# A change to a kernel

A Trainium2 kernel in raw Bass for eight cores. Each change is traced through the code before it is run; then its result is given, and at the end why.

## The inputs

From the reference program:

~~~python
kernel_name = 'mk_prb_d1_jaxref_1024_4d715f'
def setup_inputs(seed: int = 0):
    np.random.seed(seed)
    _w = jnp.asarray
    def _L0_attn_setup():
        import jax, jax.numpy as jnp
        import numpy as np
        NUM_HEADS = 16
        EPS = 1e-05
        key = jax.random.key(seed)
        ks = jax.random.split(key, 9)
        B, S, D = (2, 2048, 1024)
        s = 1.0 / np.sqrt(D)
        return {'x': jax.random.normal(ks[0], (B, S, D), dtype=jnp.float32), 'Wq': jax.random.uniform(ks[1], (D, D), jnp.float32, -s, s), 'bq': jax.random.uniform(ks[2], (D,), jnp.float32, -s, s), 'Wk': jax.random.uniform(ks[3], (D, D), jnp.float32, -s, s), 'bk': jax.random.uniform(ks[4], (D,), jnp.float32, -s, s), 'Wv': jax.random.uniform(ks[5], (D, D), jnp.float32, -s, s), 'bv': jax.random.uniform(ks[6], (D,), jnp.float32, -s, s), 'Wo': jax.random.uniform(ks[7], (D, D), jnp.float32, -s, s), 'bo': jax.random.uniform(ks[8], (D,), jnp.float32, -s, s)}
    _L0_attn_in = _L0_attn_setup()
    def _L0_ffn_setup():
        import jax, jax.numpy as jnp
        import numpy as np
        LN_EPS = 1e-12
        key = jax.random.key(seed)
        ks = jax.random.split(key, 8)
        B, S, H, I, E = (4, 2048, 1024, 4096, 8)
        sH = 1.0 / np.sqrt(H)
        sI = 1.0 / np.sqrt(I)
        return {'hidden_states': jax.random.normal(ks[0], (B, S, H), dtype=jnp.float32), 'Wr': jax.random.uniform(ks[1], (E, H), jnp.float32, -sH, sH), 'W1': jax.random.uniform(ks[2], (E, H, I), jnp.float32, -sH, sH), 'b1': jax.random.uniform(ks[3], (E, I), jnp.float32, -sH, sH), 'Wo': jax.random.uniform(ks[4], (I, H), jnp.float32, -sI, sI), 'bo': jax.random.uniform(ks[5], (H,), jnp.float32, -sI, sI), 'gamma': jnp.ones((H,), jnp.float32), 'beta': jnp.zeros((H,), jnp.float32)}
    _L0_ffn_in = _L0_ffn_setup()
    _d = {
        "L0_attn_x": _L0_attn_in["x"],
        "L0_attn_Wq": _L0_attn_in["Wq"],
        "L0_attn_bq": _L0_attn_in["bq"],
        "L0_attn_Wk": _L0_attn_in["Wk"],
        "L0_attn_bk": _L0_attn_in["bk"],
        "L0_attn_Wv": _L0_attn_in["Wv"],
        "L0_attn_bv": _L0_attn_in["bv"],
        "L0_attn_Wo": _L0_attn_in["Wo"],
        "L0_attn_bo": _L0_attn_in["bo"],
        "L0_ffn_Wr": _L0_ffn_in["Wr"],
        "L0_ffn_W1": _L0_ffn_in["W1"],
        "L0_ffn_b1": _L0_ffn_in["b1"],
        "L0_ffn_Wo": _L0_ffn_in["Wo"],
        "L0_ffn_bo": _L0_ffn_in["bo"],
        "L0_ffn_gamma": _L0_ffn_in["gamma"],
        "L0_ffn_beta": _L0_ffn_in["beta"],
    }
    _x0 = _d["L0_attn_x"]
    _d["L0_attn_x"] = jax.random.normal(jax.random.fold_in(jax.random.key(seed), 1), (4, 4096, 1024), dtype=_x0.dtype)
    del _x0
    return _d
~~~

## The kernel

This version passes the check below. Parts that the changes do not touch are left out, as marked.

~~~python
import numpy as np
import ml_dtypes
from contextlib import ExitStack
import concourse.bass as bass
import concourse.mybir as mybir
from concourse.bass_utils import run_bass_kernel_spmd
F32 = mybir.dt.float32
BF16 = mybir.dt.bfloat16
I32 = mybir.dt.int32
AF = mybir.ActivationFunctionType
ALU = mybir.AluOpType
AX = mybir.AxisListType.X
BF = ml_dtypes.bfloat16
D = 1024
S = 4096
T = 2048
NE = 8
NP = 8
CAP = 288
NSLOT = NE * CAP
NBLK = NSLOT // 128
NPASS = 8
XR = 864
HR = 768
EPS1 = 1e-5
EPS3 = 1e-12
def groups_first():
    out = []
    for k in range(4):
        out.append([("Q", k), ("K", k), ("K", 4 + k), ("V", k), ("NQ", k), ("NK", k),
                    ("V", 4 + k), ("NK", 4 + k)])
    return out
def groups_fill(g):
    out = [("Q", i) for i in range(4)] + [("K", i) for i in range(8)]
    out += [("V", 0), ("V", 1)] + [("NQ", i) for i in range(4)] + [("V", 2), ("V", 3)]
    out += [("NK", i) for i in range(4)] + [("V", 4), ("V", 5)]
    out += [("NK", i) for i in range(4, 8)] + [("V", 6), ("V", 7)]
    if g == 1:
        out.append(("RT", 0))
    return out
def n_units(kind):
    return 8 if kind in ("Q", "K", "V") else 1
def base_of(g):
    return 32 * g + (1 if g >= 2 else 0)
def index_of(g):
    seq = [x for blk in groups_first() for x in blk] if g == 0 else groups_fill(g)
    return {key: base_of(g) + i for i, key in enumerate(seq)}
def n_parts(kind):
    return {"V": 4, "RT": 2}.get(kind, 1)
def n_steps(kind):
    return {"Q": 8, "K": 8, "V": 2}.get(kind, 1)
# ... lines 52 to 56 left out
        kind = two[0][0]
# ... lines 58 to 61 left out
    def spread(rate):
        plan, at, credit = [[] for _ in range(128)], 0, 0.0
        for n in range(124):
            credit = min(credit + rate, 3.0)
            if at < len(runs) and runs[at] is None:
                at += 1
                continue
            while at < len(runs) and runs[at] and credit >= 1 and len(plan[n]) < 2:
                if plan[n] and plan[n][-1][:3] != runs[at][:3]:
                    break
                plan[n].append(runs[at])
                at += 1
                credit -= 1
        return plan, at >= len(runs) - 1
    rate = 1.0
    while not spread(rate)[1]:
        rate += 0.01
    return spread(rate)[0]
def build():
    nc = bass.Bass("TRN2", target_bir_lowering=False)
    x_h = nc.dram_tensor("xseq", [S, D], F32, kind="ExternalInput").ap()
    wq_h = nc.dram_tensor("wq_c", [NP, 128, 1024], F32, kind="ExternalInput").ap()
    wk_h = nc.dram_tensor("wk_c", [NP, 128, 1024], F32, kind="ExternalInput").ap()
    wv_h = nc.dram_tensor("wv_c", [NP, 128, 1024], F32, kind="ExternalInput").ap()
    wo_h = nc.dram_tensor("wo_c", [128, 8 * 1024], F32, kind="ExternalInput").ap()
    sm_h = nc.dram_tensor("small_c", [128, 344], F32, kind="ExternalInput").ap()
    w1_h = nc.dram_tensor("w1_c", [NE * 16, 128, 2048], F32, kind="ExternalInput").ap()
    wo2_h = nc.dram_tensor("wo2_c", [16, 128, 2048], F32, kind="ExternalInput").ap()
    bo_h = nc.dram_tensor("bo_b", [128, D], F32, kind="ExternalInput").ap()
    bo2_h = nc.dram_tensor("bo2_b", [128, D], F32, kind="ExternalInput").ap()
    ga_h = nc.dram_tensor("ga_b", [128, D], F32, kind="ExternalInput").ap()
    be_h = nc.dram_tensor("be_b", [128, D], F32, kind="ExternalInput").ap()
    y_h = nc.dram_tensor("y", [T, D], F32, kind="ExternalOutput").ap()
    xn_scr = nc.dram_tensor("xn_scr", [T, D], BF16, kind="Internal").ap()
    xb_scr = nc.dram_tensor("xb_scr", [T, D], F32, kind="Internal").ap()
    res_scr = nc.dram_tensor("res_scr", [T, D], F32, kind="Internal").ap()
    w1bf = nc.dram_tensor("w1bf", [NE * 16, 128, 2048], BF16, kind="Internal").ap()
    wo2bf = nc.dram_tensor("wo2bf", [16, 128, 2048], BF16, kind="Internal").ap()
    cf = np.zeros((128, 145), dtype=np.float32)
    cf[:, 0:128] = np.eye(128)
    cf[:, 128:136] = 8.0 - np.arange(8)
    cf[:, 136:144] = CAP * np.arange(8) - 1.0
    cf[:, 144] = np.arange(128)
    iota_c = nc.inline_tensor(np.ascontiguousarray(np.broadcast_to(np.arange(128, dtype=np.float32), (128, 128))),
                              name="iota_c").ap()
    cf_c = nc.inline_tensor(cf, name="cf_c").ap()
    cb = np.zeros((128, 384), dtype=BF)
    cb[:, 0:128] = np.eye(128)
    cb[:64, 128:192] = 1
    cb[64:, 192:256] = 1
    cb[:, 256:384] = np.triu(np.ones((128, 128)))
    cb_c = nc.inline_tensor(cb, name="cb_c").ap()
    ctx = ExitStack()
    with ctx:
        E = ctx.enter_context
        def sb(stack, name, cols, dt):
            return stack.enter_context(nc.sbuf_tensor(name, [128, cols], dt))
        constf = sb(ctx, "constf", 145, F32)
        constb = sb(ctx, "constb", 384, BF16)
        small = sb(ctx, "small", 344, F32)
        idf, w8, ecol = constf[:, 0:128], constf[:, 128:136], constf[:, 136:144]
        iota, rowid = constf[:, 0:128], constf[:, 144:145]
        idb, bones, up = constb[:, 0:128], constb[:, 128:256], constb[:, 256:384]
        wrt, b1s = small[:, 0:64], small[:, 64:320]
        bqs, bks, bvs = small[:, 320:328], small[:, 328:336], small[:, 336:344]
        epsA = sb(ctx, "epsA", 1, F32)
        epsC = sb(ctx, "epsC", 1, F32)
        bn = [sb(ctx, f"bn{j}", 12, F32) for j in range(2)]
        mv = [sb(ctx, f"mv{j}", 2, F32) for j in range(2)]
        sd = [sb(ctx, f"sd{j}", 1, F32) for j in range(2)]
        rs = [sb(ctx, f"rs{j}", 1, F32) for j in range(2)]
        nmr = [sb(ctx, f"nmr{j}", 1, F32) for j in range(2)]
        nta = sb(ctx, "nta", 1, F32)
        ntb = sb(ctx, "ntb", 1, F32)
        mx = sb(ctx, "mx", 12, F32)
        mq = sb(ctx, "mq", 1, F32)
        mk = sb(ctx, "mk", 1, F32)
        msw = sb(ctx, "msw", 1, F32)
        msi = sb(ctx, "msi", 1, I32)
        negm = [sb(ctx, f"negm{j}", 1, F32) for j in range(2)]
        srow = sb(ctx, "srow", 16, F32)
        sblk = sb(ctx, "sblk", 16, F32)
        npi = sb(ctx, "npi", 1, I32)
        idxg = sb(ctx, "idxg", NBLK, I32)
        idxs = sb(ctx, "idxs", NBLK, I32)
        st_x = ExitStack()
        xnT = sb(st_x, "xnT", 8 * S, BF16)
        st_x.close()
        wo2 = sb(ctx, "wo2", 32 * 1024, BF16)
        st_a = ExitStack()
        O_u = sb(st_a, "O_u", 16 * 1024, BF16)
        wo = sb(st_a, "wo", 8 * 1024, BF16)
        st_a.close()
        st_a = ExitStack()
        xtf = [sb(st_a, f"xtf{j}", D, F32) for j in range(2)]
        st_a.close()
        st_a = ExitStack()
        xe = [sb(st_a, f"xe{j}", D, BF16) for j in range(4)]
        xeT = sb(st_a, "xeT", 7168, BF16)
        xb = [sb(st_a, f"xb{j}", D, F32) for j in range(2)]
        rb = [sb(st_a, f"rb{j}", D, F32) for j in range(2)]
        gas = sb(st_a, "gas", D, F32)
        bes = sb(st_a, "bes", D, F32)
        st_a.close()
        st_a = ExitStack()
        oneR2 = sb(st_a, "oneR2", 2048, BF16)
        oneB2 = sb(st_a, "oneB2", 16 * 54, BF16)
        lsum2 = sb(st_a, "lsum2", 54, F32)
        ltok2 = sb(st_a, "ltok2", 18, F32)
        lout2 = sb(st_a, "lout2", 18, F32)
        st_a.close()
        E(nc.sbuf_tensor("ow_region", [128, 24 * 1024], BF16))
        st_w = ExitStack()
        stA = sb(st_w, "stA", 512, F32)
        stB = sb(st_w, "stB", 512, F32)
        sums = sb(st_w, "sums", 512, F32)
        rec = sb(st_w, "rec", 512, F32)
        ones = sb(st_w, "ones", 128, BF16)
        smask = sb(st_w, "smask", 128, F32)
        lg = sb(st_w, "lg", 128, F32)
        lm = sb(st_w, "lm", 16, F32)
        eq = sb(st_w, "eq", 128, F32)
        oh = sb(st_w, "oh", 128, BF16)
        pc = sb(st_w, "pc", 256, F32)
        cum = sb(st_w, "cum", 128, F32)
        rk = sb(st_w, "rk", 128, F32)
        rsel = sb(st_w, "rsel", 16, F32)
        dsel = sb(st_w, "dsel", 16, F32)
        cmx = sb(st_w, "cmx", 1, F32)
        cnp = sb(st_w, "cnp", 1, F32)
        st_w.close()
        st_w = ExitStack()
        sb(st_w, "upto_rec", 2048, F32)
        oneR = sb(st_w, "oneR", 2048, BF16)
        oneB = sb(st_w, "oneB", 16 * 54, BF16)
        lsum = sb(st_w, "lsum", 54, F32)
        ltok = sb(st_w, "ltok", 18, F32)
        lout = sb(st_w, "lout", 18, F32)
        st_w.close()
        w1r = [sb(ctx, f"w1r{j}", 2048, BF16) for j in range(4)]
        st_b = ExitStack()
        KT = [None, None]
        QT = [None, None]
        V = [None, None]
# ... lines 206 to 214 left out
        P = [sb(st_c, f"P{j}", 1024, BF16) for j in range(6)]
# ... lines 216 to 236 left out
        def ps(stack, name, cols, dt):
            return stack.enter_context(nc.psum_tensor(name, [128, cols], dt))
# ... lines 239 to 241 left out
        fb = [ps(pa, f"fb{j}", 512, F32) for j in range(2)]
        pa.close()
        pa = ExitStack()
        tp1 = [ps(pa, f"tp1_{j}", 1024, F32) for j in range(2)]
        pb = ps(pa, "pb", 1024, BF16)
        lgp = ps(pa, "lgp", 512, F32)
        pa.close()
        pa = ExitStack()
        yp = [ps(pa, f"yp{j}", 1024, F32) for j in range(2)]
        zp = [ps(pa, f"zp{j}", 512, F32) for j in range(2)]
        xp = [ps(pa, f"xp{j}", 1024, BF16) for j in range(2)]
        pa.close()
        def sem(name):
            return E(nc.semaphore(name))
        s_cst = sem("s_cst")
        s_bos = sem("s_bos")
        s_ms = sem("s_ms")
        s_xl = [sem(f"s_xl{j}") for j in range(4)]
        s_st = sem("s_st")
        s_sq = sem("s_sq")
        s_nm = sem("s_nm")
        s_tr = sem("s_tr")
        s_xf = sem("s_xf")
        s_xo = sem("s_xo")
        s_xp = sem("s_xp")
        s_rt = sem("s_rt")
        s_nr = sem("s_nr")
        s_xns = [sem(f"s_xns{j}") for j in range(2)]
        s_xbs = [sem(f"s_xbs{j}") for j in range(2)]
        s_w = [sem(f"s_w{j}") for j in range(2)]
        s_F = sem("s_F")
        s_E = sem("s_E")
        s_E0 = sem("s_E0")
        s_sqr = sem("s_sqr")
        s_ng = sem("s_ng")
        s_S = sem("s_S")
        s_P = sem("s_P")
        s_X = sem("s_X")
        s_H = sem("s_H")
        s_V = sem("s_V")
        s_cp = sem("s_cp")
        s_O = sem("s_O")
        s_d = sem("s_d")
        s_lg = sem("s_lg")
        s_oh = sem("s_oh")
        s_dst = sem("s_dst")
        s_io = sem("s_io")
        s_li = sem("s_li")
        s_lp = sem("s_lp")
        s_wo = sem("s_wo")
        s_w1c = [sem(f"s_w1c{j}") for j in range(4)]
# ... lines 293 to 350 left out
        def squares_upto(g, key):
            kind, i = key
            if g == 0:
                return 3 * (i % 4) + (1 if kind == "NQ" else 2 if i < 4 else 3)
            return 12 + 3 * (g - 1) + (1 if kind == "NQ" else 2 if i < 4 else 3)
        def square_slot(g, key):
            kind, i = key
            if g == 0:
                return 0 if kind == "NQ" else 1 if i < 4 else 2
            return i % 4
        def blocks_of_step(e):
            lo = (CAP * (e - 1)) // 128 if e >= 1 else 0
            return list(range(lo, CAP * e // 128)) if e >= 1 else []
        def loads_of_step(e):
            if e + 1 >= NE:
                return []
            lo = -(-CAP * (e + 1) // 128)
            return list(range(lo, -(-CAP * (e + 2) // 128)))
# ... lines 369 to 377 left out
        def sp_ffn_weights(sy):
            for k in range(NE * 16):
                if k >= 8:
                    sy.wait_ge(f_Z, 2 * (k - 8) + 2)
                sy.dma_start(out=w1r[k % 8][:, :], in_=w1bf[k]).then_inc(f_w[k % 8], 16)
        def meet(eng):
            eng.sem_inc(b_in, 1)
            eng.wait_ge(b_go, 1)
            eng.sem_inc(b_out, 1)
        @block.sync
        def _(sy):
            for i in range(32):
                row = (i // 2) * 128 + (T if i % 2 else 0)
                if i >= 4:
                    sy.wait_ge(s_nm, i - 3)
                sy.dma_start(out=xt[i % 4][:, :], in_=x_h[row:row + 128, :]).then_inc(s_xl[i % 4], 16)
            sy.wait_ge(s_tr, 32)
            sy.dma_start(out=iota, in_=iota_c[:, :]).then_inc(s_io, 16)
            sy.wait_ge(s_dst, 1)
            n = sy.value_load(npi[0:1, 0:1])
            sy.wait_ge(s_F, n_groups)
            sy.dma_start(out=bos[:, :], in_=bo_h[:, :]).then_inc(s_bos, 16)
            sy.wait_ge(s_wo2c, 16 * 16)
            for c in range(16):
                sy.wait_ge(s_P, 128 * (NP - 1) + 6 * c + 1)
                sy.dma_start(out=wo2[:, c * 2048:(c + 1) * 2048], in_=wo2bf[c]).then_inc(s_wo2, 16)
            sy.wait_ge(s_O, 32)
            sy.wait_ge(f_ix, 1)
            for j in range(4):
                sy.wait_ge(s_w1c[j], 16 * 32)
            for k in range(4):
                sy.dma_start(out=w1r[k][:, :], in_=w1bf[k]).then_inc(f_w[k], 16)
            for tt in range(16):
                sy.wait_ge(s_oa, tt + 1)
                grp = 0 if tt < 5 else 1 if tt < 12 else 2
                sy.dma_start(out=res_scr[tt * 128:(tt + 1) * 128, :], in_=rt[tt][:, :]).then_inc(s_rs[grp], 16)
                if tt == 8:
                    sy.wait_ge(s_rs[0], 16 * 5)
                    for k in range(4, 8):
                        sy.dma_start(out=w1r[k][:, :], in_=w1bf[k]).then_inc(f_w[k], 16)
                    sy.dma_start(out=bo2s[:, :], in_=bo2_h[:, :]).then_inc(s_gb, 16)
            sy.wait_ge(s_op, 16)
            sy.dma_start(out=gas[:, :], in_=ga_h[:, :]).then_inc(s_gb, 16)
            sy.dma_start(out=bes[:, :], in_=be_h[:, :]).then_inc(s_gb, 16)
            for k in range(8, NE * 16):
                sy.wait_ge(f_Z, 2 * (k - 8) + 2)
                sy.dma_start(out=w1r[k % 8][:, :], in_=w1bf[k]).then_inc(f_w[k % 8], 16)
            with sy.If(n > 1):
                with sy.Fori(1, n) as _p:
                    meet(sy)
                    sp_ffn_weights(sy)
        def gp_gather_xe(ge, b):
            if b >= 4:
                ge.wait_ge(f_T, b - 3)
            ge.indirect_dma_start(
                out=xe[b % 4][:, :], out_offset=None, in_=xn_scr[:, :],
                in_offset=bass.IndirectOffsetOnAxis(idxg[:, b:b + 1], 0)).then_inc(f_g[b % 4], 16)
# ... lines 435 to 446 left out
        def gp_beta(ge, b):
            ge.wait_ge(f_xb[b % 2], 16 * (b // 2 + 1))
            ge.tensor_tensor(out=xb[b % 2][:, :], in0=xb[b % 2][:, :], in1=bo2s[:, :],
                             op=ALU.add).then_inc(f_b2, 1)
            ge.wait_ge(f_rb[b % 2], 16 * (b // 2 + 1))
            ge.wait_ge(f_xg[b % 2], 16 * (b // 2 + 1))
            ge.tensor_tensor(out=rb[b % 2][:, :], in0=rb[b % 2][:, :], in1=xg[b % 2][:, :],
                             op=ALU.add).then_inc(f_xa, 1)
            ge.wait_ge(f_xa, b + 1)
            ge.tensor_tensor(out=rb[b % 2][:, :], in0=rb[b % 2][:, :], in1=bes[:, :],
                             op=ALU.add).then_inc(f_be, 1)
        def gp_scatter(ge, b):
            ge.wait_ge(f_o, b + 1)
            ge.indirect_dma_start(
                out=y_h[:, :], out_offset=bass.IndirectOffsetOnAxis(idxs[:, b:b + 1], 0),
                in_=xb[b % 2][:, :], in_offset=None,
                bounds_check=T - 1, oob_is_err=False).then_inc(f_sc[b % 2], 16)
# ... lines 464 to 489 left out
        def _(ge):
            def load_w(g):
                ge.dma_start(out=wqkv[g % 2][:, 0:1024], in_=wq_h[g]).then_inc(s_w[g % 2], 16)
                ge.dma_start(out=wqkv[g % 2][:, 1024:2048], in_=wk_h[g]).then_inc(s_w[g % 2], 16)
                ge.dma_start(out=wqkv[g % 2][:, 2048:3072], in_=wv_h[g]).then_inc(s_w[g % 2], 16)
# ... lines 495 to 508 left out
            def cast_w1(k):
                if k >= 4:
                    ge.wait_ge(s_w1c[k % 4], 16 * (k // 4))
                ge.dma_start(out=w1bf[k], in_=w1_h[k]).then_inc(s_w1c[k % 4], 16)
            for g in range(NP):
# ... lines 514 to 516 left out
                for c in range(18):
# ... lines 518 to 523 left out
                    if g == 2 and c % 4 == 3:
                        if c == 3:
                            ge.wait_ge(s_xbs[0], 16 * 8)
                            ge.wait_ge(s_xbs[1], 16 * 8)
                            ge.wait_ge(s_rt, 16)
                        lo = 2048 * (c // 4)
                        ge.dma_start(out=wo[:, lo:lo + 2048], in_=wo_h[:, lo:lo + 2048]).then_inc(s_wo, 16)
# ... lines 531 to 535 left out
            for b in range(4):
                gp_gather_xe(ge, b)
            gp_ffn(ge, True)
            with ge.If(n > 1):
                with ge.Fori(1, n) as _p:
# ... lines 541 to 557 left out
        def te_block_in(te, b):
            te.wait_ge(f_g[b % 4], 16 * (b // 4 + 1))
            if b >= 2:
                te.wait_ge(f_X, b - 1)
            for kc in range(8):
                ins = te.transpose(xp[b % 2][:, kc * 128:(kc + 1) * 128],
                                   xe[b % 4][:, kc * 128:(kc + 1) * 128], idb[:, :])
            ins.then_inc(f_T, 1)
        def te_hidden(te, e, ic):
# ... lines 567 to 574 left out
            lo = (e * CAP) % XR
            for kc in range(8):
                ins = te.matmul(zp[z % 2][:, 0:CAP],
                                w1r[k % 8][:, kc * 256 + (ic % 2) * 128:kc * 256 + (ic % 2 + 1) * 128],
                                xeT[:, kc * XR + lo:kc * XR + lo + CAP],
                                start=(kc == 0), stop=(kc == 7))
            ins.then_inc(f_Z, 1)
        def te_out(te, b, ic):
# ... lines 583 to 618 left out
        def _(te):
            def unit(key, u):
# ... lines 621 to 634 left out
                elif kind == "V":
                    j = u // 2
                    for kc in range((u % 2) * 4, (u % 2) * 4 + 4):
                        tok = (4 * i + j) * 128
                        ins = te.matmul(bank[:, j * 128:(j + 1) * 128],
                                        xnT[:, kc * S + tok:kc * S + tok + 128],
                                        w[:, 2048 + kc * 128:2048 + (kc + 1) * 128],
                                        start=(kc == 0), stop=(kc == 7))
                else:
                    te.wait_ge(s_sqr, squares_upto(0, key))
                    sl = square_slot(0, key)
                    ins = te.matmul(bank[:, :], bones[:, :], sqq[:, sl * 512:(sl + 1) * 512],
                                    start=True, stop=True)
                if u == n_units(kind) - 1:
                    ins.then_inc(s_F, 1)
# ... lines 650 to 666 left out
                        r1 = r0 + 64
                        if kind in ("Q", "K"):
                            off = (0 if kind == "Q" else 1024) + u * 128
                            ins = te.matmul(fb[b][:, :], w[r0:r1, off:off + 128],
                                            xnT[r0:r1, u * S + i * 512:u * S + (i + 1) * 512],
                                            start=(phase == 0 and u == 0), stop=(phase == 1 and last))
                        elif kind == "V":
                            tok = (4 * i + part) * 128
                            ins = te.matmul(fb[b][:, part * 128:(part + 1) * 128],
                                            xnT[r0:r1, k * S + tok:k * S + tok + 128],
                                            w[r0:r1, 2048 + k * 128:2048 + (k + 1) * 128],
                                            start=(phase == 0 and k == 0), stop=(phase == 1 and k == 7))
                        elif kind == "RT":
                            m = ones if part else up
                            ins = te.matmul(fb[b][:, part * 128:(part + 1) * 128], m[r0:r1, :], oh[r0:r1, :],
                                            start=(phase == 0), stop=(phase == 1))
                        else:
                            sl = square_slot(g, (kind, i))
                            ins = te.matmul(fb[b][:, :], bones[r0:r1, :], sqq[r0:r1, sl * 512:(sl + 1) * 512],
                                            start=(phase == 0), stop=(phase == 1))
                        if last and phase == 1 and part == n_parts(kind) - 1 and (kind != "V" or k == 7):
                            ins.then_inc(s_F, 1)
                if last and phase == 0:
                    ins.then_inc(s_H, 1)
                    halves[0] += 1
            te.wait_ge(s_cst, 16 * 3)
            first = groups_first()
            for i in range(36):
                a = i - 1
                if 0 <= a < 32:
                    te.wait_ge(s_nm, a + 1)
                    t = a // 2
                    if a % 2 == 0:
                        if t >= 2:
                            te.wait_ge(s_xf, t - 1)
                        for kc in range(8):
                            ins = te.transpose(tp1[t % 2][:, kc * 128:(kc + 1) * 128],
                                               xnf[t % 2][:, kc * 128:(kc + 1) * 128], idf[:, :])
                    else:
                        if t >= 1:
                            te.wait_ge(s_xp, t)
                        for kc in range(8):
                            ins = te.transpose(pb[:, kc * 128:(kc + 1) * 128],
                                               xnb[t % 2][:, kc * 128:(kc + 1) * 128], idb[:, :])
                    ins.then_inc(s_tr, 1)
                r = i - 3
                if 0 <= r < 32 and r % 2 == 0:
                    t = r // 2
                    te.wait_ge(s_xf, t + 1)
                    for kc in range(8):
                        ins = te.matmul(lgp[:, t * 8:(t + 1) * 8],
                                        xtf[t % 2][:, kc * 128:(kc + 1) * 128],
                                        wrt[:, kc * 8:(kc + 1) * 8], start=(kc == 0), stop=(kc == 7))
                    ins.then_inc(s_rt, 1)
                if i >= 10:
                    k = (i - 10) // 8
                    if k < 3:
                        todo = first[k][(i - 10) % 8:(i - 10) % 8 + 1]
                        at_first = (i - 10) % 8 == 0
                    else:
                        todo = first[3] if i == 35 else []
                        at_first = i == 35
                    if at_first:
                        te.wait_ge(s_w[0], 48)
                        te.wait_ge(s_xo, 4 * k + 4)
                        te.wait_ge(s_xp, 4 * k + 4)
                    for key in todo:
                        for u in range(n_units(key[0])):
                            unit(key, u)
            seen = [-1]
            def copied(f):
                if f > seen[0]:
                    if f in out_ve:
                        te.wait_ge(s_E, out_ve[f])
                    else:
                        te.wait_ge(s_E0, out_se[f])
                    seen[0] = f
            def scores(n):
                g, r = divmod(n, 128)
# ... lines 746 to 750 left out
                for h in range(2):
                    ins = te.matmul(sc[n % 2][:, h * 512:(h + 1) * 512],
                                    KT[g % 2][h * 64:(h + 1) * 64, c * 128:(c + 1) * 128],
                                    QT[g % 2][h * 64:(h + 1) * 64, qt * 512:(qt + 1) * 512],
                                    start=True, stop=True)
                ins.then_inc(s_S, 1)
            def values(n, rows, h, x):
                c = n % 32
                lo = rows * 64
                first = rows == 0 if h == x else rows == 1
                return te.matmul(acc[h][:, :],
                                 V[(n // 128) % 2][lo:lo + 64, c * 192 + h * 64:c * 192 + h * 64 + 128],
                                 P[n % 6][lo:lo + 64, h * 512:(h + 1) * 512],
                                 start=(c == 0 and first), stop=(c == 31 and not first))
# ... lines 765 to 779 left out
            for p in range(513):
# ... lines 781 to 790 left out
                if a >= 0:
                    te.wait_ge(s_P, a + 2)
                    copied(idx[a // 128][("V", (a % 32) // 4)])
                    if a == 0:
                        te.wait_ge(s_lg, 1)
                    if a % 32 == 0 and a > 0:
                        for two, part, phase, u in plan[0]:
# ... lines 798 to 838 left out
            te.wait_ge(s_wo2, 16 * 16)
            te_ffn(te, True)
            with te.If(n > 1):
                with te.Fori(1, n) as _p:
# ... lines 843 to 851 left out
        def se_block_in(se, b):
            se.wait_ge(f_T, b + 1)
            view = xeT[:, 0:8 * XR].rearrange("p (k r) -> p k r", r=XR)
            src = xp[b % 2][:, :].rearrange("p (k r) -> p k r", r=128)
            lo = (b * 128) % XR
            n = min(128, XR - lo)
            if n < 128:
                se.activation(out=view[:, :, 0:128 - n], in_=src[:, :, n:128], func=AF.Copy)
            se.activation(out=view[:, :, lo:lo + n], in_=src[:, :, 0:n], func=AF.Copy).then_inc(f_X, 1)
        def se_gelu(se, e, ic):
            z = e * 32 + ic
            se.wait_ge(f_Z, z + 1)
            lo = (e * CAP) % HR
            n = min(CAP, HR - lo)
            bias = b1s[:, ic * 8 + e:ic * 8 + e + 1]
            if n < CAP:
                se.activation(out=hT[:, ic * HR:ic * HR + CAP - n], in_=zp[z % 2][:, n:CAP],
                              func=AF.Gelu, bias=bias)
            se.activation(out=hT[:, ic * HR + lo:ic * HR + lo + n], in_=zp[z % 2][:, 0:n],
                          func=AF.Gelu, bias=bias).then_inc(f_G, 1)
        def se_ffn(se, first):
            for e in range(NE):
                ins_b = loads_of_step(e)
                for ic in range(32):
                    if first and e == 0 and ic == 0:
                        se.wait_ge(s_rs[0], 16 * 5)
                        se.wait_ge(s_rs[1], 16 * 7)
                    if first and e == 0 and ic == 13:
                        se.wait_ge(s_rs[2], 16 * 4)
                    se_gelu(se, e, ic)
                    if ic % 8 == 4 and ic // 8 >= 1 and ic // 8 - 1 < len(ins_b):
                        se_block_in(se, ins_b[ic // 8 - 1])
            for k in range(3):
                j = (NBLK - 3 + k) % 2
                se.wait_ge(f_vs, k + 1)
                se.activation(out=sd[j][:, :], in_=mv[j][:, 1:2], func=AF.Sqrt,
                              bias=epsC[:, :]).then_inc(f_sq, 1)
        @block.scalar
        def _(se):
            for dst, src in [(constf, cf_c), (constb, cb_c), (small, sm_h)]:
                se.dma_start(out=dst[:, :], in_=src[:, :]).then_inc(s_cst, 16)
            xview = xnT[:, :].rearrange("p (k r) -> p k r", r=S)
            first = groups_first()
            def project(key):
                kind, i = key
                if kind not in ("Q", "K"):
                    return
                f = idx[0][key]
                dst, bias = (QT[0], bqs[:, 0:1]) if kind == "Q" else (KT[0], bks[:, 0:1])
                slot = 0 if kind == "Q" else 1 if i < 4 else 2
                se.wait_ge(s_F, f + 1)
                if i % 4 >= 1:
                    se.wait_ge(s_F, idx[0][{0: ("NQ", i - 1), 1: ("NK", i - 1), 2: ("NK", i - 1)}[slot]] + 1)
                se.activation(out=sqq[:, slot * 512:(slot + 1) * 512], in_=fb[f % 2][:, :],
                              func=AF.Square, bias=bias).then_inc(s_sqr, 1)
                se.activation(out=dst[:, i * 512:(i + 1) * 512], in_=fb[f % 2][:, :],
                              func=AF.Identity, bias=bias).then_inc(s_E0, 1)
            for i in range(36):
                a = i - 1
                if 0 <= a < 32:
                    t = a // 2
                    se.wait_ge(s_nr, a + 1)
                    if t >= 2:
                        se.wait_ge(s_tr, a - 3)
                        if a % 2 == 0:
                            se.wait_ge(s_xns[t % 2], 16 * (t // 2))
                            se.wait_ge(s_xbs[t % 2], 16 * (t // 2))
                    dst = xnf[t % 2] if a % 2 == 0 else xnb[t % 2]
                    se.activation(out=dst[:, :], in_=xt[a % 4][:, :], func=AF.Identity,
                                  bias=nmr[a % 2][:, :], scale=rs[a % 2][:, :]).then_inc(s_nm, 1)
                if i < 32:
# ... lines 923 to 953 left out
            def o_apply(tt):
                se.wait_ge(s_or, tt + 1)
                se.activation(out=rt[tt][:, :], in_=rt[tt][:, :], func=AF.Identity,
                              bias=nmr[tt % 2][:, :], scale=rs[tt % 2][:, :]).then_inc(s_oa, 1)
# ... lines 958 to 970 left out
            n = se.value_load(npi[0:1, 0:1])
            se_ffn(se, True)
            with se.If(n > 1):
                with se.Fori(1, n) as _p:
# ... lines 975 to 978 left out
        def ve_onehot(ve, link, R, B):
            for tt in range(16):
                ve.tensor_scalar(out=R[:, tt * 128:(tt + 1) * 128], in0=iota, scalar1=srow[:, tt:tt + 1],
                                 scalar2=None, op0=ALU.is_equal)
            b4 = B[:, :].rearrange("p (t k b) -> p t k b", k=3, b=NBLK)
            link(ve.tensor_tensor(out=b4[:, :, 0, :], in0=sblk[:, :].unsqueeze(2).to_broadcast([128, 16, NBLK]),
                                  in1=iota[:, 0:NBLK].unsqueeze(1).to_broadcast([128, 16, NBLK]),
                                  op=ALU.is_equal))
            ve.tensor_scalar(out=b4[:, :, 1, :], in0=b4[:, :, 0, :], scalar1=rowid, scalar2=None, op0=ALU.mult)
            return ve.tensor_tensor(out=b4[:, :, 2, :], in0=b4[:, :, 0, :],
                                    in1=iota[:, 0:16].unsqueeze(2).to_broadcast([128, 16, NBLK]), op=ALU.mult)
        def ve_lists(ve, link, total, tok, out):
            link(ve.scalar_tensor_tensor(out=tok[:, :], in0=total[:, 36:54], scalar=128.0, in1=total[:, 18:36],
                                         op0=ALU.mult, op1=ALU.add))
            link(ve.scalar_tensor_tensor(out=out[:, :], in0=total[:, 0:18], scalar=-float(T), in1=tok[:, :],
                                         op0=ALU.mult, op1=ALU.add))
            link(ve.tensor_scalar(out=idxs[:, :], in0=out[:, :], scalar1=float(T), scalar2=None, op0=ALU.add))
            ve.tensor_copy(out=idxg[:, :], in_=tok[:, :]).then_inc(f_ix, 1)
# ... lines 997 to 1039 left out
        def _(ve):
            chain = [0]
            def link(ins):
                ins.then_inc(s_d, 1)
                chain[0] += 1
                ve.wait_ge(s_d, chain[0])
            def copy_out(g, key):
# ... lines 1047 to 1050 left out
                if kind == "Q":
                    ve.tensor_scalar(out=QT[g % 2][:, i * 512:(i + 1) * 512], in0=bank[:, :],
                                     scalar1=bqs[:, g:g + 1], scalar2=None, op0=ALU.add).then_inc(s_E, 1)
                elif kind == "K":
                    ve.tensor_scalar(out=KT[g % 2][:, i * 512:(i + 1) * 512], in0=bank[:, :],
                                     scalar1=bks[:, g:g + 1], scalar2=None, op0=ALU.add).then_inc(s_E, 1)
                elif kind == "V":
                    ve.tensor_copy(
# ... lines 1059 to 1061 left out
                elif kind == "RT":
                    ve.tensor_copy(out=pc[:, :], in_=bank[:, 0:256]).then_inc(s_E, 1)
                else:
                    col = i if kind == "NQ" else 4 + i
                    ve.reduce_max(out=mx[:, col:col + 1], in_=bank[:, :], axis=AX).then_inc(s_E, 1)
            def square(src, lo, hi, slot):
                ve.tensor_tensor(out=sqq[:, slot * 512:slot * 512 + hi - lo], in0=src[:, lo:hi],
                                 in1=src[:, lo:hi], op=ALU.mult).then_inc(s_sqr, 1)
            def bound(g):
                f = max(idx[g][("NK", 7)], idx[g][("NQ", 3)])
                ve.wait_ge(s_E, out_ve[f])
                ve.reduce_max(out=mq[:, :], in_=mx[:, 0:4], axis=AX)
                link(ve.reduce_max(out=mk[:, :], in_=mx[:, 4:12], axis=AX))
                link(ve.tensor_tensor(out=mq[:, :], in0=mq[:, :], in1=mk[:, :], op=ALU.mult))
                ve.tensor_copy(out=msw[0:64, :], in_=mq[64:128, :])
                link(ve.tensor_copy(out=msw[64:128, :], in_=mq[0:64, :]))
                link(ve.tensor_tensor(out=mq[:, :], in0=mq[:, :], in1=msw[:, :], op=ALU.max))
                link(ve.tensor_scalar(out=msi[:, :], in0=mq[:, :].bitcast(I32), scalar1=0.5,
                                      scalar2=532487669.0, op0=ALU.mult, op1=ALU.add))
                if g >= 2:
                    ve.wait_ge(s_P, 128 * (g - 1))
                ve.tensor_scalar(out=negm[g % 2][:, :], in0=msi[:, :].bitcast(F32), scalar1=-0.13125,
                                 scalar2=None, op0=ALU.mult).then_inc(s_ng, 1)
            ve.memset(epsA[:, :], EPS1)
            ve.memset(epsC[:, :], EPS3)
            ve.wait_ge(s_cst, 16 * 3)
            first = groups_first()
            def prologue(key):
                if key[0] not in ("Q", "K"):
                    copy_out(0, key)
            for i in range(36):
                a = i - 1
                if 0 <= a < 32:
                    ve.wait_ge(s_sq, a + 1)
                    if a >= 2:
                        ve.wait_ge(s_nm, a - 1)
                    link(ve.reciprocal(out=rs[a % 2][:, :], in_=sd[a % 2][:, :]))
                    ve.scalar_tensor_tensor(out=nmr[a % 2][:, :], in0=mv[a % 2][:, 0:1], scalar=-1.0,
                                            in1=rs[a % 2][:, :], op0=ALU.mult,
                                            op1=ALU.mult).then_inc(s_nr, 1)
                if i < 32:
                    ve.wait_ge(s_xl[i % 4], 16 * (i // 4 + 1))
                    if i >= 2:
                        ve.wait_ge(s_nr, i - 1)
                    ve.bn_stats(out=bn[i % 2][:, 0:6], in_=xt[i % 4][:, 0:512])
                    link(ve.bn_stats(out=bn[i % 2][:, 6:12], in_=xt[i % 4][:, 512:1024]))
                    ve.bn_aggr(out=mv[i % 2][:, :],
                               in_=bn[i % 2][:, :].rearrange("p (c s) -> p c s", s=6)).then_inc(s_st, 1)
                a = i - 2
                if 0 <= a < 32 and a % 2 == 0:
                    t = a // 2
                    ve.wait_ge(s_tr, a + 1)
                    if t >= 2:
                        ve.wait_ge(s_rt, t - 1)
                        ve.wait_ge(s_xo, t - 1)
                    ve.tensor_copy(out=xtf[t % 2][:, :], in_=tp1[t % 2][:, :]).then_inc(s_xf, 1)
                if 11 <= i < 35:
                    prologue(first[(i - 11) // 8][(i - 11) % 8])
            ve.wait_ge(s_rt, 16)
            ve.tensor_copy(out=lg[:, :], in_=lgp[:, 0:128]).then_inc(s_lg, 1)
            for key in first[3]:
                prologue(key)
                if key == ("NK", 7):
                    bound(0)
            def choose():
                v3 = lg[:, :].rearrange("p (t e) -> p t e", e=8)
                e3 = eq[:, :].rearrange("p (t e) -> p t e", e=8)
                ve.wait_ge(s_lg, 1)
                link(ve.tensor_reduce(out=lm[:, :], in_=v3, axis=AX, op=ALU.max))
                link(ve.tensor_tensor(out=e3, in0=v3, in1=lm[:, :].unsqueeze(2).to_broadcast([128, 16, 8]),
                                      op=ALU.is_equal))
                link(ve.tensor_tensor(out=e3, in0=e3, in1=w8[:, :].unsqueeze(1).to_broadcast([128, 16, 8]),
                                      op=ALU.mult))
                link(ve.tensor_reduce(out=lm[:, :], in_=e3, axis=AX, op=ALU.max))
                ve.tensor_tensor(out=oh[:, :].rearrange("p (e t) -> p t e", t=16), in0=e3,
                                 in1=lm[:, :].unsqueeze(2).to_broadcast([128, 16, 8]),
                                 op=ALU.is_equal).then_inc(s_oh, 1)
            def slots():
                f = idx[1][("RT", 0)]
                ve.wait_ge(s_E, out_ve[f])
                ve.wait_ge(s_ms, 4)
                ve.wait_ge(s_oh, 1)
                r3 = rk[:, :].rearrange("p (e t) -> p e t", t=16)
                rv = rk[:, :].rearrange("p (e t) -> p t e", t=16)
                link(ve.tensor_tensor_scan(out=cum[:, :], data0=smask[:, :], data1=pc[:, 128:256],
# ... lines 1147 to 1176 left out
            def drain(q):
                ve.wait_ge(s_V, 16 * (q + 1))
                if q >= 1:
                    ve.wait_ge(s_O, q)
                ve.tensor_copy(out=stA[:, :], in_=acc[0][:, :]).then_inc(s_cp, 1)
                ve.tensor_copy(out=stB[:, :], in_=acc[1][:, :]).then_inc(s_cp, 1)
            def divide(q, step):
                g, qt = divmod(q, 4)
                if step == 0:
                    ve.wait_ge(s_cp, 2 * q + 2)
                    ve.tensor_copy(out=sums[0:64, :], in_=stA[64:128, :])
                    link(ve.tensor_copy(out=sums[64:128, :], in_=stB[0:64, :]))
                elif step <= 4:
                    lo = (step - 1) * 128
                    link(ve.reciprocal(out=rec[:, lo:lo + 128], in_=sums[:, lo:lo + 128]))
                elif step == 5:
                    ve.tensor_tensor(out=stA[0:64, :], in0=stA[0:64, :], in1=rec[0:64, :], op=ALU.mult)
                    link(ve.tensor_tensor(out=stB[64:128, :], in0=stB[64:128, :], in1=rec[64:128, :],
                                          op=ALU.mult))
                else:
                    view = O_u[:, :].rearrange("p (t g c) -> p t g c", g=8, c=128)
                    ve.tensor_scalar(out=view[0:64, 4 * qt:4 * qt + 4, g, :],
                                     in0=stA[0:64, :].rearrange("p (t c) -> p t c", c=128),
                                     scalar1=bvs[0:64, g:g + 1], scalar2=None, op0=ALU.add)
                    ve.tensor_scalar(out=view[64:128, 4 * qt:4 * qt + 4, g, :],
                                     in0=stB[64:128, :].rearrange("p (t c) -> p t c", c=128),
                                     scalar1=bvs[64:128, g:g + 1], scalar2=None,
                                     op0=ALU.add).then_inc(s_O, 1)
            steps_at = {3: 0, 6: 1, 9: 2, 12: 3, 15: 4, 18: 5, 20: 6}
# ... lines 1206 to 1243 left out
            def o_add(tt):
                ve.wait_ge(s_op, tt + 1)
                ve.tensor_tensor(out=rt[tt][:, :], in0=yp[tt % 2][:, :], in1=bos[:, :],
                                 op=ALU.add).then_inc(s_ob, 1)
            def o_scale(tt):
                ve.wait_ge(s_osq, tt + 1)
                if tt >= 2:
                    ve.wait_ge(s_oa, tt - 1)
                link(ve.reciprocal(out=rs[tt % 2][:, :], in_=sd[tt % 2][:, :]))
                ve.scalar_tensor_tensor(out=nmr[tt % 2][:, :], in0=mv[tt % 2][:, 0:1], scalar=-1.0,
                                        in1=rs[tt % 2][:, :], op0=ALU.mult, op1=ALU.mult).then_inc(s_or, 1)
# ... lines 1255 to 1290 left out
_NC_CACHE = {}
def _get_nc():
    if "nc" not in _NC_CACHE:
        _NC_CACHE["nc"] = build()
    return _NC_CACHE["nc"]
def kernel(L0_attn_x, L0_attn_Wq, L0_attn_bq, L0_attn_Wk, L0_attn_bk,
           L0_attn_Wv, L0_attn_bv, L0_attn_Wo, L0_attn_bo,
           L0_ffn_Wr, L0_ffn_W1, L0_ffn_b1, L0_ffn_Wo, L0_ffn_bo,
           L0_ffn_gamma, L0_ffn_beta):
    f = np.asarray
    x = np.ascontiguousarray(f(L0_attn_x, dtype=np.float32))
    Wq = f(L0_attn_Wq, dtype=np.float32)
    Wk = f(L0_attn_Wk, dtype=np.float32)
    Wv = f(L0_attn_Wv, dtype=np.float32)
    Wo = f(L0_attn_Wo, dtype=np.float32)
    Wr = f(L0_ffn_Wr, dtype=np.float32)
    W1 = f(L0_ffn_W1, dtype=np.float32)
    Wo2 = f(L0_ffn_Wo, dtype=np.float32)
    def qkv_lay(W):
        return np.ascontiguousarray(
            W.reshape(8, 128, 8, 128).transpose(2, 1, 0, 3).reshape(8, 128, 1024))
    def per_partition(b):
        return np.ascontiguousarray(f(b, dtype=np.float32).reshape(8, 128).T)
    def rows(b):
        return np.ascontiguousarray(np.broadcast_to(f(b, dtype=np.float32).reshape(1, D), (128, D)))
    wo_c = np.ascontiguousarray(
        Wo.reshape(8, 128, 1024).transpose(1, 0, 2).reshape(128, 8192))
    wrt_c = np.ascontiguousarray(
        Wr.T.reshape(8, 128, 8).transpose(1, 0, 2).reshape(128, 64))
    w1_c = np.ascontiguousarray(
        W1.reshape(8, 8, 128, 16, 256).transpose(0, 3, 2, 1, 4).reshape(128, 128, 2048))
    wo2_c = np.ascontiguousarray(
        Wo2.reshape(16, 2, 128, 1024).transpose(0, 2, 1, 3).reshape(16, 128, 2048))
    b1_t = np.ascontiguousarray(
        f(L0_ffn_b1, dtype=np.float32).T.reshape(32, 128, 8).transpose(1, 0, 2).reshape(128, 256))
    small_c = np.ascontiguousarray(np.concatenate(
        [wrt_c, b1_t, per_partition(L0_attn_bq), per_partition(L0_attn_bk),
         per_partition(L0_attn_bv)], axis=1))
    shared = dict(wq_c=qkv_lay(Wq), wk_c=qkv_lay(Wk), wv_c=qkv_lay(Wv), wo_c=wo_c,
                  w1_c=w1_c, wo2_c=wo2_c, small_c=small_c,
                  bo_b=rows(L0_attn_bo), bo2_b=rows(L0_ffn_bo), ga_b=rows(L0_ffn_gamma),
                  be_b=rows(L0_ffn_beta))
    in_maps = []
    for c in range(8):
        b, half = divmod(c, 2)
        own = x[b, half * 2048:(half + 1) * 2048]
        par = x[b, (1 - half) * 2048:(2 - half) * 2048]
        m = dict(shared)
        m["xseq"] = np.ascontiguousarray(np.concatenate([own, par], axis=0))
        in_maps.append(m)
    nc = _get_nc()
    res = run_bass_kernel_spmd(nc, in_maps, core_ids=list(range(8)))
    out = np.empty((4, 4096, 1024), dtype=np.float32)
    for c in range(8):
        b, half = divmod(c, 2)
        out[b, half * 2048:(half + 1) * 2048] = res.results[c]["y"]
    return out
if __name__ == "__main__":
    nc = build()
    print("build ok")
~~~

## The check

Each version is built for the chip and then run in the instruction-level simulator with its race detector on. The run must end, and the outputs must be finite and agree with the reference within bounds. A version can fail by a data race, a semaphore race, a deadlock, NaN or inf, wrong values, a read of memory that it has not written, or a refusal by the build. The simulator fills memory that was never written with NaN and refuses most reads of bytes that still belong to an earlier tile. The race detector takes semaphore waits and drains, with what follows from them, as order. Queue order serves between TensorE's matmuls and transposes, except in the row-tile case below; on another engine it does not order a compute instruction's write after an earlier compute instruction's read, whatever the distance. It also counts as data races, when nothing orders them, two engines on one PSUM bank and 32-partition quadrant, reads included; two matmuls from different row tiles of one tiling mode into one bank and quadrant; and two Pool instructions in which different Q7 cores both read or both write the same 16 partitions, the cores being counted from each operand's start partition. A wait on an engine's compute instruction covers its earlier compute instructions. Most reads of SBUF or PSUM bytes last written under another tensor's name are refused, padding included.

## Change 1, to the kernel above

~~~diff
--- before.py
+++ after.py
@@ -84,7 +84,8 @@
     wk_h = nc.dram_tensor("wk_c", [NP, 128, 1024], F32, kind="ExternalInput").ap()
     wv_h = nc.dram_tensor("wv_c", [NP, 128, 1024], F32, kind="ExternalInput").ap()
     wo_h = nc.dram_tensor("wo_c", [128, 8 * 1024], F32, kind="ExternalInput").ap()
-    sm_h = nc.dram_tensor("small_c", [128, 344], F32, kind="ExternalInput").ap()
+    sm_h = nc.dram_tensor("small_c", [128, 280], F32, kind="ExternalInput").ap()
+    wr_h = nc.dram_tensor("wr_c", [128, 256], F32, kind="ExternalInput").ap()
     w1_h = nc.dram_tensor("w1_c", [NE * 16, 128, 2048], F32, kind="ExternalInput").ap()
     wo2_h = nc.dram_tensor("wo2_c", [16, 128, 2048], F32, kind="ExternalInput").ap()
     bo_h = nc.dram_tensor("bo_b", [128, D], F32, kind="ExternalInput").ap()
@@ -97,11 +98,13 @@
     res_scr = nc.dram_tensor("res_scr", [T, D], F32, kind="Internal").ap()
     w1bf = nc.dram_tensor("w1bf", [NE * 16, 128, 2048], BF16, kind="Internal").ap()
     wo2bf = nc.dram_tensor("wo2bf", [16, 128, 2048], BF16, kind="Internal").ap()
-    cf = np.zeros((128, 145), dtype=np.float32)
+    cf = np.zeros((128, 153), dtype=np.float32)
     cf[:, 0:128] = np.eye(128)
     cf[:, 128:136] = 8.0 - np.arange(8)
     cf[:, 136:144] = CAP * np.arange(8) - 1.0
     cf[:, 144] = np.arange(128)
+    for e in range(8):
+        cf[e::32, 145 + e] = 1.0
     iota_c = nc.inline_tensor(np.ascontiguousarray(np.broadcast_to(np.arange(128, dtype=np.float32), (128, 128))),
                               name="iota_c").ap()
     cf_c = nc.inline_tensor(cf, name="cf_c").ap()
@@ -116,14 +119,15 @@
         E = ctx.enter_context
         def sb(stack, name, cols, dt):
             return stack.enter_context(nc.sbuf_tensor(name, [128, cols], dt))
-        constf = sb(ctx, "constf", 145, F32)
+        constf = sb(ctx, "constf", 153, F32)
         constb = sb(ctx, "constb", 384, BF16)
-        small = sb(ctx, "small", 344, F32)
+        small = sb(ctx, "small", 280, F32)
         idf, w8, ecol = constf[:, 0:128], constf[:, 128:136], constf[:, 136:144]
         iota, rowid = constf[:, 0:128], constf[:, 144:145]
         idb, bones, up = constb[:, 0:128], constb[:, 128:256], constb[:, 256:384]
-        wrt, b1s = small[:, 0:64], small[:, 64:320]
-        bqs, bks, bvs = small[:, 320:328], small[:, 328:336], small[:, 336:344]
+        four = constf[:, 145:153]
+        b1s = small[:, 0:256]
+        bqs, bks, bvs = small[:, 256:264], small[:, 264:272], small[:, 272:280]
         epsA = sb(ctx, "epsA", 1, F32)
         epsC = sb(ctx, "epsC", 1, F32)
         bn = [sb(ctx, f"bn{j}", 12, F32) for j in range(2)]
@@ -174,6 +178,8 @@
         st_w = ExitStack()
         stA = sb(st_w, "stA", 512, F32)
         stB = sb(st_w, "stB", 512, F32)
+        lsb = [stA[:, j * 128:(j + 1) * 128] for j in range(2)]
+        wrt = stB[:, 0:256]
         sums = sb(st_w, "sums", 512, F32)
         rec = sb(st_w, "rec", 512, F32)
         ones = sb(st_w, "ones", 128, BF16)
@@ -264,6 +270,8 @@
         s_xf = sem("s_xf")
         s_xo = sem("s_xo")
         s_xp = sem("s_xp")
+        s_rp = sem("s_rp")
+        s_rc = sem("s_rc")
         s_rt = sem("s_rt")
         s_nr = sem("s_nr")
         s_xns = [sem(f"s_xns{j}") for j in range(2)]
@@ -689,7 +697,7 @@
                 if last and phase == 0:
                     ins.then_inc(s_H, 1)
                     halves[0] += 1
-            te.wait_ge(s_cst, 16 * 3)
+            te.wait_ge(s_cst, 16 * 4)
             first = groups_first()
             for i in range(36):
                 a = i - 1
@@ -713,11 +721,20 @@
                 if 0 <= r < 32 and r % 2 == 0:
                     t = r // 2
                     te.wait_ge(s_xf, t + 1)
+                    if t >= 2:
+                        te.wait_ge(s_rc, t - 1)
                     for kc in range(8):
-                        ins = te.matmul(lgp[:, t * 8:(t + 1) * 8],
+                        q = kc % 4
+                        ins = te.matmul(lgp[32 * q:32 * q + 32, (t % 2) * 128:(t % 2 + 1) * 128],
+                                        wrt[:, kc * 32:(kc + 1) * 32],
                                         xtf[t % 2][:, kc * 128:(kc + 1) * 128],
-                                        wrt[:, kc * 8:(kc + 1) * 8], start=(kc == 0), stop=(kc == 7))
-                    ins.then_inc(s_rt, 1)
+                                        start=(kc < 4), stop=(kc >= 4))
+                    ins.then_inc(s_rp, 1)
+                if 2 <= r <= 32 and r % 2 == 0:
+                    t = r // 2 - 1
+                    te.wait_ge(s_rc, t + 1)
+                    te.matmul(lgp[:, 256 + t * 8:256 + (t + 1) * 8], lsb[t % 2], four,
+                              start=True, stop=True).then_inc(s_rt, 1)
                 if i >= 10:
                     k = (i - 10) // 8
                     if k < 3:
@@ -888,7 +905,7 @@
                               bias=epsC[:, :]).then_inc(f_sq, 1)
         @block.scalar
         def _(se):
-            for dst, src in [(constf, cf_c), (constb, cb_c), (small, sm_h)]:
+            for dst, src in [(constf, cf_c), (constb, cb_c), (small, sm_h), (wrt, wr_h)]:
                 se.dma_start(out=dst[:, :], in_=src[:, :]).then_inc(s_cst, 16)
             xview = xnT[:, :].rearrange("p (k r) -> p k r", r=S)
             first = groups_first()
@@ -1084,7 +1101,7 @@
                                  scalar2=None, op0=ALU.mult).then_inc(s_ng, 1)
             ve.memset(epsA[:, :], EPS1)
             ve.memset(epsC[:, :], EPS3)
-            ve.wait_ge(s_cst, 16 * 3)
+            ve.wait_ge(s_cst, 16 * 4)
             first = groups_first()
             def prologue(key):
                 if key[0] not in ("Q", "K"):
@@ -1112,13 +1129,21 @@
                     t = a // 2
                     ve.wait_ge(s_tr, a + 1)
                     if t >= 2:
-                        ve.wait_ge(s_rt, t - 1)
+                        ve.wait_ge(s_rp, t - 1)
                         ve.wait_ge(s_xo, t - 1)
                     ve.tensor_copy(out=xtf[t % 2][:, :], in_=tp1[t % 2][:, :]).then_inc(s_xf, 1)
+                a = i - 4
+                if 0 <= a < 32 and a % 2 == 0:
+                    t = a // 2
+                    ve.wait_ge(s_rp, t + 1)
+                    if t >= 2:
+                        ve.wait_ge(s_rt, t - 1)
+                    ve.tensor_copy(out=lsb[t % 2],
+                                   in_=lgp[:, (t % 2) * 128:(t % 2 + 1) * 128]).then_inc(s_rc, 1)
                 if 11 <= i < 35:
                     prologue(first[(i - 11) // 8][(i - 11) % 8])
             ve.wait_ge(s_rt, 16)
-            ve.tensor_copy(out=lg[:, :], in_=lgp[:, 0:128]).then_inc(s_lg, 1)
+            ve.tensor_copy(out=lg[:, :], in_=lgp[:, 256:384]).then_inc(s_lg, 1)
             for key in first[3]:
                 prologue(key)
                 if key == ("NK", 7):
@@ -1315,8 +1340,9 @@
         return np.ascontiguousarray(np.broadcast_to(f(b, dtype=np.float32).reshape(1, D), (128, D)))
     wo_c = np.ascontiguousarray(
         Wo.reshape(8, 128, 1024).transpose(1, 0, 2).reshape(128, 8192))
-    wrt_c = np.ascontiguousarray(
-        Wr.T.reshape(8, 128, 8).transpose(1, 0, 2).reshape(128, 64))
+    wrt_c = np.zeros((128, 8, 32), dtype=np.float32)
+    wrt_c[:, :, 0:8] = Wr.T.reshape(8, 128, 8).transpose(1, 0, 2)
+    wrt_c = np.ascontiguousarray(wrt_c.reshape(128, 256))
     w1_c = np.ascontiguousarray(
         W1.reshape(8, 8, 128, 16, 256).transpose(0, 3, 2, 1, 4).reshape(128, 128, 2048))
     wo2_c = np.ascontiguousarray(
@@ -1324,10 +1350,10 @@
     b1_t = np.ascontiguousarray(
         f(L0_ffn_b1, dtype=np.float32).T.reshape(32, 128, 8).transpose(1, 0, 2).reshape(128, 256))
     small_c = np.ascontiguousarray(np.concatenate(
-        [wrt_c, b1_t, per_partition(L0_attn_bq), per_partition(L0_attn_bk),
+        [b1_t, per_partition(L0_attn_bq), per_partition(L0_attn_bk),
          per_partition(L0_attn_bv)], axis=1))
     shared = dict(wq_c=qkv_lay(Wq), wk_c=qkv_lay(Wk), wv_c=qkv_lay(Wv), wo_c=wo_c,
-                  w1_c=w1_c, wo2_c=wo2_c, small_c=small_c,
+                  w1_c=w1_c, wo2_c=wo2_c, small_c=small_c, wr_c=wrt_c,
                   bo_b=rows(L0_attn_bo), bo2_b=rows(L0_ffn_bo), ga_b=rows(L0_ffn_gamma),
                   be_b=rows(L0_ffn_beta))
     in_maps = []
~~~

### Trace

1. Hunks in order.
- `sm_h` shrinks to 280 columns; new input `wr_h` is [128, 256].
- `cf` grows to 153 columns; `cf[e::32, 145 + e] = 1.0`.
- `constf` 153, `small` 280; new view `four`; `b1s`, `bqs`, `bks`, `bvs` move.
- `lsb[j]` are views of `stA[:, 0:256]`; `wrt` is a view of `stB[:, 0:256]`.
- New semaphores `s_rp`, `s_rc`.
- TensorE waits `s_cst >= 64`.
- Router matmuls write quadrants of `lgp[:, 0:256]` and raise `s_rp`; a new reducing matmul writes `lgp[:, 256 + 8t ...]` and raises `s_rt`.
- ScalarE issues a fourth DMA, `wr_h` into `wrt`, on `s_cst`.
- VectorE waits `s_cst >= 64`.
- VectorE: the `xtf` guard becomes `s_rp`; a new copy `lgp` to `lsb` raises `s_rc`; `lg` now reads `lgp[:, 256:384]`.
- Host: `wrt_c` padded to 32 columns per chunk and passed as `wr_c`.

2. Layout of `small`. The host concatenates 256 + 8 + 8 + 8 = 280 columns. The views 0:256, 256:264, 264:272 and 272:280 match that order.

3. Arithmetic. For chunk `kc`, `wrt[:, kc*32:(kc+1)*32]` is [K=128, M=32] and `xtf` is [K=128, N=128], so the output is [32, 128]. That matches `lgp[32*q:32*q+32, 128 columns]`. Quadrant q holds chunks q and q+4, with expert e at partition 32q+e and zeros in rows 8 to 31. The reducing matmul computes `lsb.T @ four`. Column e of `four` is 1 at partitions e, 32+e, 64+e and 96+e, so token n receives the sum of all eight chunks for expert e. The result is [128 tokens, 8] at column 256 + 8t, the last at 376:384, in the layout `choose` expects.

4. Legality and written-bits. The Trainium skill, "TensorE: Matmul & The Clock Gate", states that a column tile's output starts at PSUM partition 0, 32, 64 or 96; these outputs do. `start=(kc < 4)` clears only its own quadrant, and `kc + 4` adds into the same quadrant and columns. The reducing matmul has `start=True` and clears bits over the whole bank, but it stands after all eight matmuls of a tile in TensorE's queue, with no group open. Data in columns 256:384 survives later clears. All these matmuls read partitions 0 to 127, so no two row tiles are involved. The sums come out right.

5. `s_cst`. Four DMAs add 16 each, and both printed waits are 64. GpSimd's or ScalarE's own waits on `s_cst`, if any, are left out. The printed waits agree with the increments.

6. Who writes the new names? `wrt` is written by the DMA as a view of `stB` and read under the same tensor. `lsb[t % 2]` is written whole by VectorE before `te.wait_ge(s_rc, t + 1)` passes. `four` arrives with `constf`. `stB` shares `ow_region` with `xb`, `rb` and `oneR2`, whose printed uses are in the FFN phase. `drain` later overwrites `stA` and `stB` after `ve.wait_ge(s_rt, 16)`, which covers TensorE's last reads of both. No unwritten read appears in the printed lines.

7. Counts and deadlock. Quadrant group t issues at i = 2t+3, so t = 0..15 gives `s_rp` 16. The reducing matmul t issues at r = 2t+2, i = 2t+5, ending at i = 35 with `s_rt` 16. VectorE's copy t issues at i = 2t+4, ending at i = 34 with `s_rc` 16. Copy t needs `s_rp >= t+1` from TensorE's i = 2t+3, which needs `s_xf >= t+1` from VectorE's i = 2t+2 and `s_rc >= t-1` from i = 2t. Reduce t needs copy t from i = 2t+4. Every new wait points to an earlier trip of the other engine, so these waits form no cycle.

8. SBUF reuse. Copy t overwrites `lsb[t % 2]`, last read by reduce t-2; `ve.wait_ge(s_rt, t - 1)` covers it. The `xtf[t % 2]` copy is guarded by `s_rp >= t-1`, which is group t-2, TensorE's reader of that buffer, and by the unchanged `s_xo` wait. Both close.

9. The bank. `lgp = ps(pa, "lgp", 512, F32)` is 2 KiB per partition. With `tp1` at 2 × 2 banks and `pb` at 2 KiB ahead of it, `lgp` is one bank. The Trainium skill, "PSUM — Partial Sum Buffer", states that two engines on one bank and quadrant collide even at disjoint columns. Copy t reads all four quadrants of that bank. Before the change VectorE read `lgp` only after `s_rt >= 16`; now it reads inside the loop. Is each copy ordered against every TensorE write to the bank?

10. First trips.
- TensorE i=3: group 0 writes columns 0:128; `s_rp` = 1.
- VectorE i=4: first the `xtf[1]` copy (`s_xf` = 2), then `wait_ge(s_rp, 1)` and copy 0 reads columns 0:128; `s_rc` = 1 at its completion.
- TensorE i=5: waits `s_nm >= 5`, `s_xf >= 1`, then `te.wait_ge(s_xf, 2)`. With t = 1 the guard `if t >= 2` is skipped, and group 1 writes columns 128:256.

`s_xf >= 2` covers the `xtf[1]` copy and earlier VectorE work, and copy 0 comes after it. `s_nm >= 5` follows `s_nr >= 5`, raised by VectorE at i=5, after copy 0 in its queue. That chain needs testing.

11. The indirect chain. TensorE at trip i waits `s_nm >= a + 1` with a = i-1, so at i=5 the value is 5, ScalarE's a = 4. That activation waits `se.wait_ge(s_nr, 5)`. VectorE raises `s_nr` to 5 at a = 4, i = 5, after copy 0 at i=4. A wait on an engine's compute instruction covers its earlier compute instructions, so group 1 is ordered after copy 0. In general group t+1 at i = 2t+5 follows VectorE's `nmr` instruction of i = 2t+5, which follows copy t at i = 2t+4. This holds while a < 32; group 15 at i = 33 waits through a = 32, outside the range.

12. The tail. At i = 32 TensorE waits `s_nm >= 32`, raised through VectorE's `nmr` instruction at i = 32, which precedes copy 14 in that same trip. Group 15 at i=33 waits `s_xf >= 16`, also before copy 14, and `s_rc >= 14`, which is copy 13. `todo` at i = 32 is `first[2][6]`, whose waits in `unit` are left out; VectorE's `prologue` for `first[2][5]` at i = 32 stands after copy 14, but `first[2][6]` = ("V", 6) reuses the bank of `first[2][4]`, copied at i = 31. No printed line orders group 15 after copy 14.

13. The other direction. Copy t waits `s_rp >= t+1`, raised by group t. Reduce t-1 is issued directly after group t in the same trip and writes columns 256+ of all four quadrants. Take t = 1: TensorE i=5 issues group 1 (`s_rp` = 2), waits `s_rc >= 1`, and issues reduce 0 (`s_rt` = 1). VectorE i=6 waits `s_rp >= 2`, and has no `s_rt` wait. Of its other waits up to then, `s_tr >= 5` is the transpose at TensorE i=5, which precedes group 1; `s_nm`, `s_sq` and `s_nr` lead to ScalarE, whose printed `s_tr` wait is `a - 3`, older still. For t >= 2 the wait `s_rt >= t-1` covers reduce t-2 only. Reduce t-1 in turn waits for copy t-1 only. So reduce 0 and copy 1 touch one bank and the same quadrants with no order either way, and the pair recurs up to reduce 14 with copy 15.

14. Weighing. Shapes, values, counts and SBUF reuse close. The pair in step 13 is unordered on every schedule and first arises at t = 1; the tail gap of step 12 comes later. Part of ScalarE's loop is left out, but an order from there would need a wait on TensorE's i=6 transpose or on `s_rt`, and no printed line gives it. A refusal of the column-tiled fp32 matmul by the build would come earlier, but no rule found forbids it. The forecast is a data race, a PSUM bank conflict on `lgp` between the reducing matmul and VectorE's copy.

Verdict before the run: it fails with a data race (chance of passing: 7 in 100).

### Result

The version failed with a data race.

~~~text
PsumBankConflict: PSUM bank conflict (core 0): DVE READ(lgp) and the earlier PE WRITE(lgp) both use PSUM bank 5, partitions 0-31, and nothing orders them: the earlier instruction is PE instruction #57 and engine DVE is only synchronized with PE instructions through #56.
Prior Instruction I-2085 :  PE Matmult out=[dt.float32@lgp_set+256:[[512, 128], [1, 8]]] in=[dt.float32@constf_set+145:[[153, 128], [1, 8]], dt.float32@stA_set:[[512, 128], [1, 128]]] start_tensor_calc=True stop_tensor_calc=True tile_size=(128, 128) tile_position=(0, 0)  update:S[s_rt]++1
Current Instruction I-29999 : DVE TensorCopy out=[dt.float32@stA_set+128:[[512, 128], [1, 128]]] in=[dt.float32@lgp_set+128:[[512, 128], [1, 128]]]  update:S[s_rc]++1
~~~

## Trying a fix

Step 13 found this fault: PE instruction 57 writes `lgp+256`, raising `s_rt`; the DVE copy of `lgp+128` is synchronized only through 56. A repair must put reduce t-1 before group t, so `s_rp` covers it; its `s_rc` wait then also closes step 12's tail.

~~~diff
--- before.py
+++ after.py
@@ -719,4 +719,9 @@
                     ins.then_inc(s_tr, 1)
                 r = i - 3
+                if 2 <= r <= 32 and r % 2 == 0:
+                    t = r // 2 - 1
+                    te.wait_ge(s_rc, t + 1)
+                    te.matmul(lgp[:, 256 + t * 8:256 + (t + 1) * 8], lsb[t % 2], four,
+                              start=True, stop=True).then_inc(s_rt, 1)
                 if 0 <= r < 32 and r % 2 == 0:
                     t = r // 2
@@ -731,9 +736,4 @@
                                         start=(kc < 4), stop=(kc >= 4))
                     ins.then_inc(s_rp, 1)
-                if 2 <= r <= 32 and r % 2 == 0:
-                    t = r // 2 - 1
-                    te.wait_ge(s_rc, t + 1)
-                    te.matmul(lgp[:, 256 + t * 8:256 + (t + 1) * 8], lsb[t % 2], four,
-                              start=True, stop=True).then_inc(s_rt, 1)
                 if i >= 10:
                     k = (i - 10) // 8
~~~

Copy t's wait `s_rp >= t + 1` now covers reduce t-1, and group t follows copy t-1 through `s_rc >= t`. Copy t-1 needs only group t-1 and older reduces, so no cycle arises; both counts still end at 16. The remaining risks are a fault hidden behind this one, above all in left-out lines, and router near-ties that the regrouped fp32 sums decide differently. Chance of passing: 85 in 100.

The patched version passed the check.

The patch cures the fault in the simulator; it was not run on a chip. It gives up the overlap of reduce t-1 with copy t, which one bank forbids, and leaves the `s_rc` guard, `t - 1`, redundant. The try's "must" is too strong: a `ve.wait_ge(s_rt, t)` before copy t, for t >= 1, would also order the pair of step 13 (not run). The forecast's "needs only group t-1 and older reduces" is false: `ve.wait_ge(s_tr, a + 1)` and the `s_xo` wait precede that copy too. The step 12 tail rests on left-out lines; no run tested it alone.

## Why change 1 failed

The deciding rule is in the Trainium skill, "PSUM — Partial Sum Buffer": two engines may not use one bank and quadrant unordered, even at disjoint columns. In the original kernel the printed read of `lgp` stood behind `ve.wait_ge(s_rt, 16)`, after TensorE's last router matmul. A chip could be harmed (not run): that page reports error 1004 and wrong reads when such accesses overlap.

The trace in hindsight. The forecast was right. Step 13 decided it.

Step 13 says "`s_nm`, `s_sq` and `s_nr` lead to ScalarE", but VectorE raises `s_nr` itself. It also omitted `s_xo >= 1` at i = 6, raised in left-out lines.

Step 6 says "`stB` shares `ow_region` with `xb`, `rb` and `oneR2`". `stB` is allocated after `ow_region`, which stays live, and likely overlaps `upto_rec` and `w1r[0]`.

Step 12 rested on the left-out `unit`. Its tail gap is absent from the patched version, where `s_rc >= 15` precedes group 15.

The results settle step 14's doubts: the build accepted the matmuls, and no left-out wait ordered the pair.

To carry over. When a change makes one engine read or write a PSUM bank while another engine still uses it, check each access against every access of the other engine to that bank and quadrant, whatever the columns. Look first at an instruction issued just after the one that raises the semaphore the other engine waits on.
